# A change to a kernel

A Trainium2 kernel in Tile. Each change is traced through the code before it is run; then its result is given, and at the end why.

## The inputs

From the reference program:

~~~python
kernel_name = 'mk_xattn_ffn_d2_seqx_r8_ca89b7'
~~~

The reference program's inputs, by name, type and shape:

~~~text
x: float32 [64, 128, 128]
fside_BxSxS_0: float32 [64, 128, 128]
ctx_1024: float32 [64, 120, 128]
L0_xattn_Wq: float32 [128, 128]
L0_xattn_bq: float32 [128]
L0_xattn_Wk: float32 [128, 128]
L0_xattn_bk: float32 [128]
L0_xattn_Wv: float32 [128, 128]
L0_xattn_bv: float32 [128]
L0_xattn_Wp: float32 [128, 128]
L0_xattn_bp: float32 [128]
L0_ffn_wqkv: float32 [24, 128]
L0_ffn_w1: float32 [8, 704, 128]
L0_ffn_w2: float32 [8, 128, 352]
L1_xattn_W_q: float32 [128, 128]
L1_xattn_b_q: float32 [128]
L1_xattn_W_k: float32 [128, 128]
L1_xattn_b_k: float32 [128]
L1_xattn_W_v: float32 [128, 128]
L1_xattn_b_v: float32 [128]
L1_xattn_W_o: float32 [128, 128]
L1_xattn_b_o: float32 [128]
L1_ffn_Wg: float32 [8, 128]
L1_ffn_bg: float32 [8]
L1_ffn_W1: float32 [8, 64, 128]
L1_ffn_W2: float32 [8, 128, 64]
~~~

## The kernel

This version passes the check below. Parts that the changes do not touch are left out, as marked.

~~~python
from contextlib import ExitStack
import concourse.bass as bass
import concourse.tile as tile
from concourse import mybir
from concourse.masks import make_identity
from concourse._compat import with_exitstack
F32 = mybir.dt.float32
I32 = mybir.dt.int32
AF = mybir.ActivationFunctionType
ALU = mybir.AluOpType
AX = mybir.AxisListType
PSUM = bass.MemoryType.PSUM
ET = mybir.EngineType
ORDERED = {ET.PE, ET.Activation, ET.DVE, ET.Pool}
B = 64
GB = 4
NG = B // GB
S = 128
D = 128
# ... lines 20 to 23 left out
KF = 128
KC = 120
E = 8
ROW = D + E
F = 352
NF = 3
TT = 256
CAP = B * S + TT
NTL = (2 * B * S + E * (TT - 1)) // TT
GA = 10
NA = (2 * GA * GB * S - E * (TT - 1)) // TT
R = 64
# ... lines 36 to 39 left out
def transformer_kernel(ctx, tc, a, out):
    nc = tc.nc
    const = ctx.enter_context(tc.tile_pool(name="const", bufs=1))
    resid = ctx.enter_context(tc.tile_pool(name="resid", bufs=1))
    xg = []
# ... lines 45 to 52 left out
    begin.enter_context(tc.manual_schedule(engines=ORDERED | {ET.SP}))
# ... lines 54 to 58 left out
    def load_const(name, shape, src):
        t = const.tile(shape, F32, name=f"c_{name}", tag=f"c_{name}")
        nc.sync.dma_start(t, src)
        return t
# ... lines 63 to 74 left out
    rows = ctx.enter_context(tc.tile_pool(name="rows", bufs=2))
    class Norm:
# ... lines 77 to 81 left out
        def stats(self, b):
            if self.n < 2:
                if b % GB == 0:
                    self.halves[b // GB] = stat.tile(
                        [S, GB, 6], F32, name=f"st{self.n}", tag=f"st{self.n}", bufs=3
                    )
                nc.vector.bn_stats(self.halves[b // GB][:, b % GB, :], xg[b // GB][:, b % GB, :])
                return
            st = stat.tile([S, 6], F32, name="st", tag="st")
            nc.vector.bn_stats(st, xg[b // GB][:, b % GB, :])
            nc.vector.bn_aggr(self.mv[:, b, :], st)
# ... lines 93 to 120 left out
        def roots(self, b0, b1):
            if self.n < 2:
                for g in range(b0 // GB, b1 // GB):
                    self.put_together(g)
                return
            r = self.rstd[:, b0:b1]
            nc.gpsimd.tensor_scalar(r, self.mv[:, b0:b1, 1], EPS, 1.0, ALU.add, ALU.mult)
            nc.gpsimd.tensor_tensor(r, r, power.to_broadcast([S, b1 - b0]), ALU.pow)
            nc.gpsimd.tensor_scalar(
                self.mv[:, b0:b1, 0], self.mv[:, b0:b1, 0], -1.0, 1.0, ALU.mult, ALU.mult
            )
        def normed(self, g, pool=rows, bufs=2, width=D, xn=None, js=range(GB)):
            if xn is None:
                xn = pool.tile([S, GB, width], F32, name="xn", tag="xn", bufs=bufs)
            for j in js:
                b = g * GB + j
                nc.gpsimd.tensor_scalar(
                    xn[:, j, :D], xg[g][:, j, :], self.mv[:, b, 0:1], self.rstd[:, b : b + 1],
                    ALU.add, ALU.mult,
                )
            return xn
# ... lines 142 to 145 left out
    norms = [Norm(n) for n in range(4)]
# ... lines 147 to 161 left out
    def keys_of(w, src, g, n0, pk):
        nc.tensor.matmul(
            pk[:, : GB * n0], lhsT=w["wk"], rhs=src.rearrange("d b k -> d (b k)"),
            start=True, stop=True,
        )
        for v in range(NV):
            nc.scalar.activation(
                K2[g % 2][:, v, :, 0:n0], pk[:, : GB * n0].rearrange("p (b k) -> p b k", b=GB),
                AF.Identity, bias=w["bk"][:, v : v + 1], scale=kmask[:, v : v + 1],
            )
# ... lines 172 to 185 left out
    def attention(layer, w, norm, first, aside):
# ... lines 187 to 190 left out
        with ExitStack() as es:
            work = es.enter_context(tc.tile_pool(name=f"work{layer}", bufs=2))
# ... lines 193 to 200 left out
            src, q4s, xnTs, ps_, pavs, pts, ots, normed = {}, {}, {}, {}, {}, {}, {}, {}
            def loads(g):
                n = KF if first else KC
                t = work.tile([D, GB, n], F32, name="kvT", tag="kvT")
# ... lines 205 to 220 left out
            def mtile():
                return banks.tile([128, 512], F32, name="bank", tag="bank")
# ... lines 223 to 338 left out
            def round_(ba, bc, rnd):
                one, two = ((0, 2), (1, 3)) if rnd % 2 == 0 else ((1, 3), (0, 2))
# ... lines 341 to 358 left out
            def values(b, v):
# ... lines 360 to 364 left out
                for i in range(2):
                    for c, (_, n) in enumerate(chunks):
# ... lines 367 to 373 left out
            def out1(b):
                ov = rows.tile([128, NV * S], F32, name="ov", tag="ov")
                nc.scalar.copy(ov, pavs.pop(b)[:, : NV * S])
                ots[b] = ov
            def out2(b):
                ov = ots.pop(b)
# ... lines 380 to 387 left out
                nc.vector.tensor_tensor(
                    o, pt[:, :, 0:HD], rs.unsqueeze(2).to_broadcast([S, H, HD]), ALU.mult
                )
                pts[b] = o
            def out3(b):
                pt = mtile()
                nc.tensor.transpose(pt[:, :S], pts.pop(b).rearrange("q h d -> q (h d)"), ident)
# ... lines 395 to 397 left out
            def out4(b):
                po = mtile()
                nc.tensor.matmul(po[:, :D], lhsT=oTs.pop(b), rhs=w["wo"], start=True, stop=True)
                pos_[b] = po
            def out5(b):
                xr = xg[b // GB][:, b % GB, :]
                nc.vector.tensor_tensor(xr, xr, pos_.pop(b)[:, :D], ALU.add)
                aside.made(b)
            def norm_of(g):
                if g < NG:
                    normed[g] = norm.normed(g)
                    biased(g)
            def biased(g):
                nc.gpsimd.tensor_tensor(
                    xg[g], xg[g], w["bo"].unsqueeze(1).to_broadcast([S, GB, D]), ALU.add
                )
            if first:
# ... lines 415 to 428 left out
            for it in range(B + 5):
                def on(back, *steps):
                    b = it - back
                    if 0 <= b < B:
                        for f in steps:
                            f(b)
                def rounds(*which):
                    ba = it if it < B else None
                    bc = it - 2 if 0 <= it - 2 < B else None
# ... lines 438 to 440 left out
                if first and it % GB == 2:
                    norm_of(it // GB + 2)
                if 2 <= it <= B + 1:
                    ps_[it - 2] = work.tile([128, nc_, 4, 512], F32, name="p", tag="p")
# ... lines 445 to 448 left out
                if first:
# ... lines 450 to 464 left out
                    aside.end(it, work, mtile)
                else:
                    on(3, *vals)
                    rounds(0, 1)
                    aside.piece(mtile)
                    if it < GB - 1:
                        prep_batch(it + 1)
                    prep(it, 0)
                    on(4, out3)
                    on(3, out2)
                    on(5, out4)
                    aside.call(it, mtile)
                    prep(it, 1)
# ... lines 478 to 488 stand in the diff
                    aside.fetch_for(it)
                    aside.call(it, mtile)
                ps_.pop(it - 3, None)
                yield
            aside.rest(mtile)
    QM = 2 * GB
    order = const.tile([128, E], F32, name="order")
    for e in range(E):
        nc.vector.memset(order[:, e : e + 1], float(E - e))
    class Router:
        def __init__(self, pool, layer, norm, nlog, wr, logits, chosen, xnT_of, parts, when=(8, 9)):
# ... lines 500 to 502 left out
            self.logits, self.chosen, self.xnT_of, self.parts = logits, chosen, xnT_of, parts
            self.lg, self.rows, self.mtile, self.t = {}, {}, None, -1
            self.done, self.last, self.probe = 0, [], None
            self.gens = [self.back(), self.front(), self.sent()]
            self.due = [0, 0, 0]
        def call(self, probe, mtile):
            self.mtile, self.probe = mtile, probe
            self.t += 1
            for k, gen in enumerate(self.gens):
                if self.due[k] <= self.t:
                    self.due[k] = next(gen, 1 << 30)
        def rest(self, mtile):
            self.mtile = mtile
            self.t = 1 << 20
            while min(self.due) < 1 << 30:
                self.call(None, mtile)
        def sent(self):
            while self.last or min(self.due[:2]) < 1 << 30:
                if self.last:
                    self.last.pop(0)(self.probe)
                yield self.t + (2 if self.t < 2 * B else 1)
        def front(self):
            for q, gs in enumerate(self.parts):
                for u, g in enumerate(gs):
                    made_at, at = self.when
                    yield 2 * (GB * g + made_at)
                    self.norm.roots(GB * g, GB * g + GB)
                    made = self.norm.normed(g, self.rp, 6, ROW)
                    yield 2 * (GB * g + at)
                    xnT = self.xnT_of(g)
                    self.norm.turned(made, self.mtile(), xnT)
                    yield 2 * (GB * g + at) + 1
# ... lines 535 to 539 left out
                    self.rows[q].append(made)
# ... lines 541 to 551 left out
        def back(self):
            for q, gs in enumerate(self.parts):
                while self.done <= q:
                    yield 0
                n = len(gs) * GB
                lg = self.lg.pop(q)[:, :n, :]
                l = []
                yield from self.logits(self, lg, n, l)
                yield from self.best(l[0], n, l)
                yield from self.chosen(self, gs[0] * GB, n, self.rows.pop(q), *l[1:])
        def tl(self, name, n, w=E):
            return self.rp.tile([S, QM, w], F32, name=name, tag=name)[:, :n, :]
        def best(self, lg, n, l):
            tl = self.tl
            def wide(x):
                return x.to_broadcast([S, n, E])
            order_b = order.unsqueeze(1).to_broadcast([S, n, E])
            def first_at(l, m, name):
                eq = tl("eq", n)
                nc.vector.tensor_tensor(eq, l, wide(m), ALU.is_equal)
                nc.vector.tensor_tensor(eq, eq, order_b, ALU.mult)
                at = tl("at", n, 1)
                nc.vector.tensor_reduce(at, eq, AX.X, ALU.max)
                one = tl(name, n)
                nc.vector.tensor_tensor(one, order_b, wide(at), ALU.is_equal)
                return one
            m1, m2 = tl("m1", n, 1), tl("m2", n, 1)
            nc.vector.tensor_reduce(m1, lg, AX.X, ALU.max)
# ... lines 580 to 583 left out
            nc.vector.tensor_scalar(cap, one1, -BIG, BIG / 2.0, ALU.mult, ALU.add)
            rest = tl("rest", n)
            nc.vector.tensor_tensor(rest, lg, cap, ALU.min)
            nc.vector.tensor_reduce(m2, rest, AX.X, ALU.max)
# ... lines 588 to 591 left out
            nc.vector.tensor_tensor(e2, m2, m1, ALU.subtract)
# ... lines 593 to 595 left out
        def shares(self, e2, n, of=1.0):
            s1, s2 = self.tl("s1", n, 1), self.tl("s2", n, 1)
            nc.vector.tensor_scalar(s1, e2, 1.0 / of, 1.0 / of, ALU.mult, ALU.add)
            nc.vector.reciprocal(s1, s1)
            nc.vector.tensor_tensor(s2, e2, s1, ALU.mult)
            return s1, s2
    def logits0(rt, mix, n, l):
        shape = [S, n, E, E]
        q = mix[:, :, 0:E].unsqueeze(3).to_broadcast(shape)
        k = mix[:, :, E : 2 * E].unsqueeze(2).to_broadcast(shape)
        v = mix[:, :, 2 * E : 3 * E].unsqueeze(2).to_broadcast(shape)
        p = rt.rp.tile([S, QM, E, E], F32, name="pp", tag="pp")[:, :n]
        r1, r2 = rt.tl("r1", n), rt.tl("r2", n)
        nc.gpsimd.tensor_tensor(p, q, k, ALU.mult)
        yield 0
        nc.vector.tensor_reduce(r1, p, AX.X, ALU.max)
        nc.gpsimd.tensor_tensor(p, p, r1.unsqueeze(3).to_broadcast(shape), ALU.subtract)
# ... lines 613 to 615 left out
        nc.vector.tensor_reduce(r1, p, AX.X, ALU.add)
        nc.gpsimd.tensor_tensor(p, p, v, ALU.mult)
        yield 0
        nc.vector.tensor_reduce(r2, p, AX.X, ALU.add)
        yield 0
        nc.vector.reciprocal(r1, r1)
        nc.vector.tensor_tensor(r2, r2, r1, ALU.mult)
        l.append(r2)
    def logits1(rt, lg, n, l):
        nc.vector.tensor_tensor(lg, lg, bg.unsqueeze(1).to_broadcast([S, n, E]), ALU.add)
        l.append(lg)
        yield 0
    hbm = ctx.enter_context(tc.tile_pool(name="hbm", bufs=1, space=bass.MemoryType.DRAM))
    xs = hbm.tile([E * CAP, ROW], F32, name="xs", tag="xs")
    ys = hbm.tile([NTL * TT, D], F32, name="ys", tag="ys")
    place = ctx.enter_context(tc.tile_pool(name="place", bufs=1))
    at = place.tile([S, B, 2], I32, name="at", tag="at")
    posns = place.tile([S, 2, B], F32, name="posns", tag="posns")
    chosen = place.tile([S, 2, B, E], F32, name="chosen", tag="chosen")
    spacer = place.tile([1, 1], F32, name="spacer", tag="spacer")
    zero = place.tile([S, 2, ROW], F32, name="zero", tag="zero")
    nc.vector.memset(zero, 0.0)
# ... lines 638 to 641 left out
    def behind(ins, earlier):
        for e in earlier:
            tc.add_manual_dep(ins.ins, e.ins.name, AFTER, reason="rows of one array")
    def scatter(probe, j, k, xn):
# ... lines 646 to 649 left out
        s = nc.gpsimd.indirect_dma_start(
            xs, bass.IndirectOffsetOnAxis(at[:, j, k : k + 1], 0), xn, None
        )
        if scatters:
            tc.declare_no_dep(s.ins, group="scatters", reason="rows of their own")
        behind(s, [scatters[-DEEP] if len(scatters) >= DEEP else spare[0]])
        tc.add_to_no_dep_group("scatters", s.ins)
        scatters.append(s)
    def dispatch(rt, q0, n, made, one1, one2, e2):
        m = rt.tl("m", n)
        nc.vector.tensor_tensor(m, one1, one2, ALU.add)
        two = [rt.tl(f"share{k}", n) for k in range(2)]
        for k, (one, share) in enumerate(zip((one1, one2), rt.shares(e2, n))):
            nc.gpsimd.tensor_copy(chosen[:, k, q0 : q0 + n, :], one)
            nc.gpsimd.tensor_tensor(two[k], one, share.to_broadcast([S, n, E]), ALU.mult)
        for u, xn in enumerate(made):
            part = slice(u * GB, u * GB + GB)
            nc.gpsimd.tensor_tensor(xn[:, :, D:], two[0][:, part, :], two[1][:, part, :], ALU.add)
        yield 0
        pm = rt.mtile()[:, : 2 * n * E].rearrange("p (u q e) -> p u q e", u=2, e=E)
        for u, w in enumerate((upper, ones)):
# ... lines 671 to 681 left out
        nc.vector.tensor_tensor_scan(
            sums[:, 1:], flat, zero[:, 0, : E * n], 0.0, ALU.add, ALU.add
# ... lines 684 to 687 left out
        nc.vector.tensor_tensor(start, filled[-1] if filled else first_row, low[:, :, 0], ALU.subtract)
        after = place.tile([S, E], F32, name=f"filled_{q0}", tag=f"filled_{q0}")
        nc.vector.tensor_tensor(after, start, high[:, :, n - 1], ALU.add)
        filled.append(after)
        yield 0
        row = rt.rp.tile([S, E, QM], F32, name="row", tag="row")[:, :, :n]
        nc.vector.tensor_tensor(row, low, counts[:, 0], ALU.add)
        nc.vector.tensor_tensor(row, row, start.unsqueeze(2).to_broadcast([S, E, n]), ALU.add)
        yield 0
        for k, one in enumerate((one1, one2)):
            nc.vector.tensor_tensor(one, one, row.rearrange("p e q -> p q e"), ALU.mult)
            pos = posns[:, k, q0 : q0 + n]
            nc.vector.tensor_reduce(pos, one, AX.X, ALU.add)
            nc.vector.tensor_copy(at[:, q0 : q0 + n, k], pos)
        for j in range(n):
            rt.last.append(lambda probe, j=j: [scatter(probe, q0 + j, k, made[j // GB][:, j % GB, :]) for k in range(2)])
    lists_ = ctx.enter_context(tc.tile_pool(name="lists", bufs=1))
    back = place.tile([S, B, 2], I32, name="back", tag="back")
# ... lines 706 to 711 stand in the diff
            skip_runtime_bounds_check_because="it is clamped where it is made",
        )
    def tiles_before(top, name, more):
        shape = [S, E, CAP // TT]
        count, nt = small(f"count_{name}", [S, E]), small(f"nt_{name}", [S, E])
        nc.vector.tensor_tensor(count, top, first_row, ALU.subtract)
        if not more:
            nc.vector.tensor_scalar(count, count, float(TT - 1), None, ALU.subtract)
        used = small("used", shape)
        nc.vector.tensor_tensor(
            used, count.unsqueeze(2).to_broadcast(shape), steps256.unsqueeze(1).to_broadcast(shape),
            ALU.is_gt,
        )
        nc.vector.tensor_reduce(nt, used, AX.X, ALU.add)
        return nt
    def summed(nt, name):
        begin = small(f"begin_{name}", [S, 1 + E])
        nc.vector.memset(begin[:, 0:1], 0.0)
        nc.vector.tensor_tensor_scan(begin[:, 1:], nt, zero[:, 0, :E], 0.0, ALU.add, ALU.add)
        return begin
    def tile_list(name, n, begin, off):
        shape = [1, n, E]
        ge = small(f"ge_{name}", shape)
        te, tr = small(f"te_{name}", [1, n]), small(f"tr_{name}", [1, n])
        none = small(f"none_{name}", [1, n])
        t = tiles[:, :n]
        nc.vector.tensor_tensor(
            ge, t.unsqueeze(2).to_broadcast(shape),
            begin[0:1, :E].unsqueeze(1).to_broadcast(shape), ALU.is_ge,
        )
        nc.vector.tensor_reduce(te, ge, AX.X, ALU.add)
        yield
        nc.vector.tensor_scalar(te, te, 1.0, None, ALU.subtract)
        nc.vector.tensor_tensor(ge, ge, off[0:1, :].unsqueeze(1).to_broadcast(shape), ALU.mult)
        yield
        nc.vector.tensor_reduce(tr, ge, AX.X, ALU.max)
        nc.vector.tensor_tensor(none, t, begin[0:1, E:].to_broadcast([1, n]), ALU.is_ge)
        nc.vector.tensor_scalar(none, none, float(E * CAP), None, ALU.mult)
        yield
        nc.vector.scalar_tensor_tensor(tr, t, float(TT), tr, ALU.mult, ALU.add)
        nc.vector.tensor_tensor(tr, tr, none, ALU.add)
        nc.vector.tensor_scalar(tr, tr, float(E * CAP - TT), None, ALU.min)
        yield
        te_i, tr_i = small(f"te_i_{name}", [1, n], I32), small(f"tr_i_{name}", [1, n], I32)
        nc.vector.tensor_copy(te_i, te)
# ... lines 757 to 762 stand in the diff
        nt = tiles_before(filled[GA // 2 - 1], "a", False)
        yield
        begin_a = summed(nt, "a")
        off = small("off_a", [S, E])
        nc.vector.scalar_tensor_tensor(off, begin_a[:, :E], -float(TT), first_row, ALU.mult, ALU.add)
        yield
        yield from tile_list("a", NA, begin_a, off)
        while len(filled) < NG // 2:
            yield
        top = filled[-1]
        nt = tiles_before(top, "b", True)
        yield
# ... lines 775 to 817 stand in the diff
                s = work.tile([128, GB, NS, S], F32, name="q4", tag="q4", bufs=3)
                return s.rearrange("p b s q -> p (b s q)")
# ... lines 820 to 829 stand in the diff
            x, y = (s[:, n + TT * k : n + TT * (k + 1)].rearrange("p (h d) -> p h d", h=2) for k in range(2))
            xT_of[t] = s[:, n + 2 * TT : n + 3 * TT]
            share = s[:, n + 3 * TT : n + 3 * TT + 2].rearrange("p (h d) -> p h d", h=2)
            first_ = scatters[2 * GA * GB - DEEP : 2 * GA * GB]
            assert len(first_) == DEEP
            for dst, src in ((x, xs[bass.ds(r, TT), :D]), (share, xs[bass.ds(r, TT), bass.ds(e + D, 1)])):
                f = nc.sync.dma_start(dst, src.rearrange("(h p) d -> p h d", p=S))
                if t < NA:
                    tc.declare_no_dep(f.ins, group="scatters", reason="rows of the first groups")
                    behind(f, first_)
                    tc.add_to_no_dep_group("scatters", f.ins)
                if dst is x:
                    nc.sync.dma_start(
                        w.rearrange("p c f -> p (c f)"),
                        a["w12"][bass.ds(e, 1)].rearrange("e p f -> p (e f)"),
                    )
            w_of[t], x_of[t], share_of[t], y_of[t] = w, x, share, y
        def zeros(e):
            r = value(TILES["top"][:, e : e + 1], E * CAP - TT)
            z = nc.sync.dma_start(xs[bass.ds(r, TT)].rearrange("(h p) d -> p h d", p=S), zero)
            tc.declare_no_dep(z.ins, group="scatters", reason="rows of no token")
            tc.add_to_no_dep_group("scatters", z.ins)
        def turn(t):
            x = x_of.pop(t)
            pt = mtile()[:, :TT]
# ... lines 855 to 857 left out
        def hidden(t):
            w, xT = w_of[t], xT_of.pop(t)
            p = work.tile([128, 2, 4, 512], F32, name="p", tag="p").rearrange("p c a n -> p (c a n)")
            hT = p[:, : NF * TT].rearrange("p (c t) -> p c t", c=NF)
            for c in range(NF):
# ... lines 863 to 867 left out
                sa = p[:, (NF + c) * TT : (NF + c + 1) * TT]
                nc.scalar.activation(sa, ph[:, 0, :], AF.Silu)
                nc.vector.tensor_tensor(hT[:, c, :], sa, ph[:, 1, :], ALU.mult)
            hT_of[t] = hT
        def project(t):
            w, hT = w_of.pop(t), hT_of.pop(t)
            po = mtile()[:, : 2 * D].rearrange("p (h d) -> p h d", h=2)
            for h in range(2):
                for c in range(NF):
                    nc.tensor.matmul(
                        po[:, h, :], lhsT=hT[:, c, h * S : (h + 1) * S], rhs=w[:, c, 256:],
                        start=(c == 0), stop=(c == NF - 1),
                    )
# ... lines 881 to 888 stand in the diff
                for _ in range(2):
# ... lines 890 to 905 stand in the diff
            yield
        yield
        fetch(2)
        turn(0)
        for t in range(NTL):
            if t + 1 < NTL:
                turn(t + 1)
            hidden(t)
            if t:
                project(t - 1)
# ... lines 916 to 923 stand in the diff
            yield
        project(NTL - 1)
    class Ahead:
        def ahead(self, it):
            for b in range(*((4, 8), (8, 12), (12, 13), (13, 14))[it] if it < 4 else (it + 10, it + 11)):
                if b < B:
                    self.lead(b)
    class Aside0(Ahead):
        def __init__(self):
            parts = [(2 * k, 2 * k + 1) for k in range(NG // 2)]
            self.steps, self.probe = lists(), None
            self.router = Router(rp, 0, norms[1], 3 * E, wr0, logits0, dispatch, self.xnT_of, parts)
        def xnT_of(self, g):
            return self.router.rp.tile([D, GB * S], F32, name="xnT", tag="xnT", bufs=1)
        def lead(self, b):
            norms[0].stats(b)
            if b % GB == GB - 1:
                norms[0].roots(b + 1 - GB, b + 1)
        def begin(self):
            self.xn = rows.tile([S, GB, D], F32, name="xn", tag="xn", bufs=2)
            norms[0].alone(0, 1, self.xn)
            norms[0].alone(1, GB, self.xn)
        def normed(self, j):
            return self.xn
        def made(self, b):
            norms[1].stats(b)
        def call(self, it, mtile):
# ... lines 951 to 956 stand in the diff
                next(self.tiles)
        def rest(self, mtile):
            for _ in self.tiles:
                pass
    rp = ctx.enter_context(tc.tile_pool(name="route", bufs=1))
    wr0 = const.tile([D, 3 * E], F32, name="c_wqkvT", tag="c_wqkvT")
    aside0 = Aside0()
    steps = attention(0, l0, norms[0], True, aside0)
    next(steps)
    l0.update(attention_weights("a0_", ("wq", "bq")))
    hmask = load_const("hmask", [128, NS], a["hmask"])
    next(steps)
    l0.update(attention_weights("a0_", ("wv", "bv")))
    smask = load_const("smask", [128, NV], a["smask"])
    load_x(1)
    next(steps)
    l0.update(attention_weights("a0_", ("wo", "bo")))
# ... lines 974 to 976 left out
    upper = load_const("upper", [128, 128], a["upper"])
    ones = load_const("ones", [128, 128], a["ones"])
    first_row = load_row("first_row", E)
    spare.append(
        nc.sync.dma_start(xs[E * CAP - TT :].rearrange("(h p) d -> p h d", p=S), zero)
    )
    aside0.begin()
    zeros_and_ones(VS[1][0])
    next(steps)
    begin.close()
    for g in range(4, NG):
        load_x(g)
    l1 = attention_weights("a1_")
# ... lines 990 to 997 stand in the diff
        for _ in range(B - 2):
            next(steps)
    with tc.manual_schedule(engines=ORDERED | {ET.SP}):
        for _ in steps:
# ... lines 1002 to 1008 stand in the diff
                nc.gpsimd.memset(t, 0.0)
                self.gates.append(t)
            parts = [(2 * k, 2 * k + 1) for k in range(GA // 2)] + [(g,) for g in range(GA, NG)]
            self.router = Router(
                rp, 1, norms[3], E, wr1, logits1, self.weigh, self.xnT_of, parts, (8.5, 9.5)
            )
            self.work = self.experts()
        def fetch(self, n):
            for b in range(self.b, min(self.b + n, B)):
                if b % 2 == 0:
                    self.got[b // 2] = self.pool.tile([S, 2, 2, D], F32, name="yb", tag="yb", bufs=5)
                y = self.got[b // 2]
                for k in range(2):
                    nc.gpsimd.indirect_dma_start(
                        y[:, k, b % 2, :], None, ys,
                        bass.IndirectOffsetOnAxis(back[:, b, k : k + 1], 0),
                    )
            self.b = min(self.b + n, B)
        def lead(self, b):
            if b % 2 == 0:
                j, y = b % GB, self.got.pop(b // 2)
                x = xg[b // GB][:, j : j + 2, :]
# ... lines 1031 to 1052 stand in the diff
        def weigh(self, rt, q0, n, made, one1, one2, e2):
            t = self.gates[0]
            self.gates.reverse()
            for one, s in zip((one1, one2), rt.shares(e2, n, 2.0)):
                nc.vector.tensor_tensor(one, one, s.to_broadcast([S, n, E]), ALU.mult)
            nc.vector.tensor_tensor(t[:, :n, :E], one1, one2, ALU.add)
            for u in range(n // GB):
                self.ready.append((q0 // GB + u, t[:, u * GB : u * GB + GB, :]))
            yield 0
        def experts(self):
            for g in range(NG):
                while not self.ready:
                    yield
                of, gates = self.ready.pop(0)
# ... lines 1067 to 1071 left out
                xnT = self.xnTs.pop(g)
# ... lines 1073 to 1080 left out
                pg = [self.mtile().rearrange("p (c t) -> p c t", c=4) for _ in range(GB)]
                for c in range(4):
                    for j in range(GB):
                        r = slice(32 * j, 32 * j + 32)
# ... lines 1085 to 1087 left out
                for j in range(GB):
                    h = hT[:, :, j * S : (j + 1) * S]
                    nc.vector.tensor_tensor(h, h, pg[j], ALU.mult)
                yield
                for j0 in range(0, GB, 2):
# ... lines 1093 to 1099 left out
                    x = xg[g][:, j0 : j0 + 2, :]
                    nc.vector.tensor_tensor(x, x, po, ALU.add)
                    if j0:
                        nc.sync.dma_start(
                            out[g * GB : (g + 1) * GB].rearrange("b p d -> p b d"), xg[g]
                        )
                    yield
        def call(self, it, mtile):
            self.router.call(None, mtile)
        def piece(self, mtile):
            self.mtile = mtile
            next(self.work, None)
        def rest(self, mtile):
            self.mtile = mtile
            while next(self.work, self) is not self:
                for _ in range(3):
# ... lines 1116 to 1125 stand in the diff
def _laid_out(inp):
    import numpy as np
    A = {k: np.asarray(v) for k, v in inp.items()}
    def moved(w):
        w = w.reshape(-1, NV, 4, 2 * HD)[:, ::-1]
        return w.transpose(0, 2, 1, 3).reshape(-1, D)
    heads = np.arange(D).reshape(4, NV, 2, HD)
    hm, km, sm = (np.zeros((D, n), np.float32) for n in (NS, NV, NV))
    for v in range(NV):
        km[heads[:, 1 - v].ravel(), v] = 1.0
        sm[np.arange(4) * 32 + 16 * v, v] = 1.0
# ... lines 1137 to 1142 left out
    k = moved(c.reshape(B * KC, D)).reshape(B, KC, 1, D)
    o["ctx_k"] = np.where(km.T > 0, k, sm.T).transpose(3, 2, 0, 1)
    v = np.zeros((B, KC, H // 2, 2, 32), np.float32)
    for i in range(2):
        v[:, :, :, i, 16 * i : 16 * i + HD] = c.reshape(B, KC, H // 2, 2, HD)[:, :, :, i]
        v[:, :, :, i, 16 * i + HD] = 1.0
    o["ctx_v"] = v.reshape(B, KC, H * 32).transpose(1, 0, 2)
    o["hmask"], o["kmask"], o["smask"] = hm, km, sm
    for p, l, names, tr in (
        ("a0_", "L0_xattn_", ("Wq", "bq", "Wk", "bk", "Wv", "bv", "Wp", "bp"), False),
        ("a1_", "L1_xattn_", ("W_q", "b_q", "W_k", "b_k", "W_v", "b_v", "W_o", "b_o"), True),
    ):
        wq, bq, wk, bk, wv, bv, wo, bo = (A[l + n] for n in names)
        if tr:
            wq, wk, wv, wo = wq.T, wk.T, wv.T, wo.T
        o[p + "wq"], o[p + "wk"] = moved(wq), moved(wk)
        o[p + "bq"] = np.where(hm > 0, moved(bq).T, np.float32(0.0))
        o[p + "bk"] = np.where(km > 0, moved(bk).T, sm)
        o[p + "wv"], o[p + "bv"] = wv, bv
        o[p + "wo"], o[p + "bo"] = wo, bo
    o["wqkvT"] = A["L0_ffn_wqkv"].T
    w1 = np.zeros((E, D, 2, NF * 128), np.float32)
    w1[..., :F] = A["L0_ffn_w1"].reshape(E, 2, F, D).transpose(0, 3, 1, 2)
    w2 = np.zeros((E, NF * 128, D), np.float32)
    w2[:, :F] = A["L0_ffn_w2"].transpose(0, 2, 1)
    w12 = np.concatenate(
        [w1.reshape(E, D, 2, NF, 128).transpose(0, 1, 3, 2, 4).reshape(E, D, NF, 256),
         w2.reshape(E, NF, 128, D).transpose(0, 2, 1, 3)], axis=3,
    )
    o["w12"] = w12.reshape(E, D, NF * 384)
    o["upper"] = np.triu(np.ones((128, 128), np.float32), 1)
    o["ones"] = np.ones((128, 128), np.float32)
    o["steps256"] = np.arange(CAP // TT, dtype=np.float32) * TT
    t = np.zeros((4, 32, 4, 2, 64), np.float32)
# ... lines 1177 to 1183 stand in the diff
    o["lw1T"] = A["L1_ffn_W1"].transpose(2, 0, 1).reshape(D, E * R)
    o["lw2T"] = A["L1_ffn_W2"].transpose(0, 2, 1).reshape(E * R, D)
    return {k: np.ascontiguousarray(v) for k, v in o.items()}
def kernel(**inputs):
    import concourse.bacc as _bacc
    from concourse.bass_utils import run_bass_kernel_spmd as _run
    nc = _bacc.Bacc("TRN2", target_bir_lowering=False, num_devices=1)
    arrays, args = {}, {}
    for name, v in _laid_out(inputs).items():
        arrays[f"in_{name}"] = v
        args[name] = nc.dram_tensor(
            f"in_{name}", v.shape, mybir.dt.from_np(v.dtype), kind="ExternalInput"
        ).ap()
    out = nc.dram_tensor("out_x", (B, S, D), F32, kind="ExternalOutput").ap()
# ... lines 1198 to 1201 left out
~~~

## The check

Each version is built for the chip and then run in the instruction-level simulator with its race detector on. The run must end, and the outputs must be finite and agree with the reference within bounds. A version can fail by a data race, a semaphore race, a deadlock, NaN or inf, wrong values, a read of memory that it has not written, or a refusal by the build. The simulator fills memory that was never written with NaN and refuses most reads of bytes that still belong to an earlier tile. Tile gives a tile its slot at its first write; tiles of one tag take their slots in the order in which the code first writes them, while other ready work may be reordered; a deadlock over slots is found when the kernel is built. The race detector takes semaphore waits and drains, with what follows from them, as order. Queue order serves between TensorE's matmuls and transposes, except in the row-tile case below; on another engine it does not order a compute instruction's write after an earlier compute instruction's read, whatever the distance. It also counts as data races, when nothing orders them, two engines on one PSUM bank and 32-partition quadrant, reads included; two matmuls from different row tiles of one tiling mode into one bank and quadrant; and two Pool instructions in which different Q7 cores both read or both write the same 16 partitions, the cores being counted from each operand's start partition. A wait on an engine's compute instruction covers its earlier compute instructions. Most reads of SBUF or PSUM bytes last written under another tensor's name are refused, padding included.

## Change 1, to the kernel above

~~~diff
--- before.py
+++ after.py
@@ -478,11 +478,10 @@
                     on(1, shift)
                     on(5, out5)
                     aside.ahead(it)
-                    if it == GB - 1 or it > GB and it % GB == 1:
+                    if it > GB and it % GB == 1:
                         norm_of(it // GB + 1)
-                    if it == 1:
-                        biased(0)
                     if it == GB - 1:
+                        normed[1] = READY[1]
                         prep_x(1)
                         prep_q(1, 0)
                         prep_q(1, 1)
@@ -706,6 +705,9 @@
     def small(name, shape, dt=F32):
         return lists_.tile(shape, dt, name=name, tag=name)
     TILES = {}
+    U = CAP // TT
+    ROUND = 1.5 * 2**23
+    row_number = lists_.tile([128, 1], F32, name="row_number", tag="row_number")
     def value(ap, most):
         return nc.values_load(
             ap, engines=(ET.SP,), min_val=0, max_val=most,
@@ -757,6 +759,41 @@
         nc.vector.tensor_copy(tr_i, tr)
         TILES[name] = te_i, tr_i
         yield
+    def tile_list_by_number(s, n):
+        shape = [S, U, E]
+        u = steps256.unsqueeze(2).to_broadcast(shape)
+        one, at_ = small("one", shape), small("used", [S, E, U])
+        one_, at_ = (t.rearrange("p a b -> p (a b)") for t in (one, at_))
+        at = at_.rearrange("p (u e) -> p u e", e=E)
+        s256, n256 = small("s256", [S, E]), small("n256", [S, E])
+        nc.vector.tensor_scalar(s256, s, float(TT), None, ALU.mult)
+        nc.vector.tensor_scalar(n256, n, float(TT), None, ALU.mult)
+        nc.vector.tensor_tensor(one, u, s256.unsqueeze(1).to_broadcast(shape), ALU.is_ge)
+        yield
+        nc.vector.tensor_tensor(at, n256.unsqueeze(1).to_broadcast(shape), u, ALU.is_gt)
+        nc.vector.tensor_tensor(one, one, at, ALU.mult)
+        yield
+        nothing = zero.rearrange("p h d -> p (h d)")[:, : U * E]
+        nc.vector.tensor_tensor_scan(at_, one_, nothing, 0.0, ALU.add, ALU.add)
+        nc.vector.tensor_tensor(at_, at_, one_, ALU.mult)
+        yield
+        nc.vector.tensor_scalar(at_, at_, row_number[:, 0:1], None, ALU.is_equal)
+        te, tr = small("te_b", [S, 1]), small("tr_b", [S, 1])
+        te_i, tr_i = small("te_i_b", [S, 1], I32), small("tr_i_b", [S, 1], I32)
+        yield
+        nc.vector.tensor_tensor(one, at, order.unsqueeze(1).to_broadcast(shape), ALU.mult)
+        nc.vector.tensor_reduce(te, one_, AX.X, ALU.add)
+        yield
+        nc.vector.tensor_tensor(one, at, u, ALU.mult)
+        nc.vector.tensor_reduce(tr, one_, AX.X, ALU.add)
+        yield
+        nc.vector.tensor_scalar(te, te, -1.0, float(E), ALU.mult, ALU.add)
+        nc.vector.scalar_tensor_tensor(tr, te, float(CAP), tr, ALU.mult, ALU.add)
+        nc.vector.tensor_scalar(tr, tr, float(E * CAP - TT), None, ALU.min)
+        nc.vector.tensor_scalar(te, te, float(E - 1), None, ALU.min)
+        nc.vector.tensor_copy(te_i, te)
+        nc.vector.tensor_copy(tr_i, tr)
+        TILES["b"] = te_i, tr_i
     def lists():
         while len(filled) < GA // 2:
             yield
@@ -775,43 +812,56 @@
         in_a, cut = small("in_a", [S, E]), small("cut", [S, 1 + E])
         nc.vector.tensor_scalar(cut, begin_a, float(NA), None, ALU.min)
         nc.vector.tensor_tensor(in_a, cut[:, 1:], cut[:, :E], ALU.subtract)
-        nc.vector.tensor_tensor(nt, nt, in_a, ALU.subtract)
-        begin_b = summed(nt, "b")
-        yield
-        off, two = small("off_b", [S, E]), small("two", [S, E])
-        nc.vector.tensor_tensor(two, in_a, begin_b[:, :E], ALU.subtract)
-        nc.vector.scalar_tensor_tensor(off, two, float(TT), first_row, ALU.mult, ALU.add)
+        yield
         top_i = small("top_i", [1, E], I32)
         nc.vector.tensor_copy(top_i, top[0:1, :])
         TILES["top"] = top_i
-        yield
-        yield from tile_list("b", NTL - NA, begin_b, off)
-        first, more, move = small("first", [S, E]), small("more", [S, E]), small("move", [S, E])
+        yield from tile_list_by_number(in_a, nt)
+        first, move = small("first", [S, E]), small("move", [S, E])
         nc.vector.scalar_tensor_tensor(first, in_a, float(TT), first_row, ALU.mult, ALU.add)
         nc.vector.scalar_tensor_tensor(move, begin_a[:, :E], float(TT), first_row, ALU.mult, ALU.subtract)
-        nc.vector.tensor_tensor(more, two, begin_a[:, :E], ALU.add)
-        nc.vector.tensor_scalar(more, more, float(NA), -float(TT), ALU.subtract, ALU.mult)
+        wide = [S, B, E]
         for k in range(2):
-            got = []
-            for n, col in enumerate((first, move, more)):
+            got, pos = [], posns[:, k]
+            for n, col in enumerate((first, move, order)):
                 yield
-                prod, by = small("prod", [S, B, E]), small(f"by_{n}", [S, B])
-                nc.vector.tensor_tensor(
-                    prod, chosen[:, k], col.unsqueeze(1).to_broadcast([S, B, E]), ALU.mult
-                )
+                prod, by = small("prod", wide), small(f"by_{n}", [S, B])
+                nc.vector.tensor_tensor(prod, chosen[:, k], col.unsqueeze(1).to_broadcast(wide), ALU.mult)
                 yield
                 nc.vector.tensor_reduce(by, prod, AX.X, ALU.add)
                 got.append(by)
             yield
-            at_, move_, more_ = got
-            nc.vector.tensor_tensor(at_, posns[:, k], at_, ALU.is_ge)
-            nc.vector.tensor_tensor(more_, more_, at_, ALU.mult)
-            nc.vector.tensor_tensor(move_, move_, more_, ALU.add)
-            nc.vector.tensor_tensor(back[:, :, k], move_, posns[:, k], ALU.add)
+            at_, move_, o = got
+            hi, u, prod = small("hi", [S, B]), small("u", [S, B]), small("prod", wide)
+            nc.vector.tensor_scalar(hi, pos, 1.0 / TT, (TT - 1) / 2.0 / TT, ALU.mult, ALU.subtract)
+            nc.vector.tensor_scalar(hi, hi, ROUND, None, ALU.add)
+            nc.vector.tensor_scalar(hi, hi, ROUND, None, ALU.subtract)
+            yield
+            nc.vector.scalar_tensor_tensor(u, o, float(U), hi, ALU.mult, ALU.add)
+            nc.vector.tensor_scalar(u, u, float(U * E), None, ALU.subtract)
+            nc.vector.tensor_tensor(
+                prod, order.unsqueeze(1).to_broadcast(wide), o.unsqueeze(2).to_broadcast(wide), ALU.is_gt
+            )
+            yield
+            nc.vector.tensor_tensor(prod, prod, u.unsqueeze(2).to_broadcast(wide), ALU.add)
+            nc.vector.tensor_tensor(prod, prod, in_a.unsqueeze(1).to_broadcast(wide), ALU.max)
+            yield
+            nc.vector.tensor_tensor(prod, prod, nt.unsqueeze(1).to_broadcast(wide), ALU.min)
+            nc.vector.tensor_reduce(u, prod, AX.X, ALU.add)
+            yield
+            nc.vector.tensor_tensor(u, u, hi, ALU.subtract)
+            nc.vector.scalar_tensor_tensor(u, u, float(TT), pos, ALU.mult, ALU.add)
+            nc.vector.tensor_tensor(move_, move_, pos, ALU.add)
+            nc.vector.tensor_tensor(at_, pos, at_, ALU.is_ge)
+            yield
+            nc.vector.tensor_tensor(u, u, move_, ALU.subtract)
+            nc.vector.tensor_tensor(u, u, at_, ALU.mult)
+            nc.vector.tensor_tensor(back[:, :, k], u, move_, ALU.add)
     SLOTS = 5
+    READY = []
     def tile_stage(work, mtile):
         w_of, x_of, xT_of, hT_of, share_of, y_of = {}, {}, {}, {}, {}, {}
-        probes = [None]
+        probes, written, groups, ybs = [None], [], set(), []
         zeros_left = list(range(E))
         def slot(t):
             if t % SLOTS < 3:
@@ -820,10 +870,10 @@
             s = work.tile([128, GB, H // 2, 2, 32], F32, name="vc", tag="vc")
             return s.rearrange("p b h i w -> p (b h i w)")
         def fetch(t):
-            name, u = ("a", t) if t < NA else ("b", t - NA)
-            te_i, tr_i = TILES[name]
-            e = value(te_i[:, u : u + 1], E - 1)
-            r = value(tr_i[:, u : u + 1], E * CAP - TT)
+            te_i, tr_i = TILES["a" if t < NA else "b"]
+            u = (slice(0, 1), slice(t, t + 1)) if t < NA else (slice(t - NA, t - NA + 1), slice(0, 1))
+            e = value(te_i[u], E - 1)
+            r = value(tr_i[u], E * CAP - TT)
             s = slot(t)
             n = NF * 3 * 128
             w = s[:, :n].rearrange("p (c f) -> p c f", c=NF)
@@ -881,8 +931,49 @@
             y, share = y_of.pop(t), share_of.pop(t)
             for h in range(2):
                 nc.vector.tensor_scalar(y[:, h, :], po[:, h, :], share[:, h, :], None, ALU.mult)
-            nc.sync.dma_start(ys[t * TT : (t + 1) * TT].rearrange("(h p) d -> p h d", p=S), y)
+            w = nc.sync.dma_start(ys[t * TT : (t + 1) * TT].rearrange("(h p) d -> p h d", p=S), y)
+            if "reads" in groups:
+                tc.declare_no_dep(w.ins, group="reads", reason="other tiles")
+            if t >= NA:
+                tc.add_to_no_dep_group("writes", w.ins)
+            written.append(w)
             probes.append(y[0:1, 0, 0:1])
+        def first_results(t):
+            u, step = divmod(t - NA - E - 1, E)
+            if not 0 <= u < 4:
+                return
+            if step == 0:
+                y = work.tile([D, GB, KF], F32, name="kvT", tag="kvT")
+                y = y.rearrange("d b k -> d (b k)").rearrange("p (k b d) -> p k b d", k=2, b=2)
+                ybs.append(y)
+                needed = written[NA : NA + E * (u + 1)]
+                for b in range(2):
+                    for k in range(2):
+                        g = nc.gpsimd.indirect_dma_start(
+                            y[:, k, b, :], None, ys,
+                            bass.IndirectOffsetOnAxis(back[:, 2 * u + b, k : k + 1], 0),
+                        )
+                        tc.declare_no_dep(g.ins, group="writes", reason="other tiles")
+                        behind(g, needed)
+                        groups.add("reads")
+                        tc.add_to_no_dep_group("reads", g.ins)
+            elif step == 1:
+                y = ybs.pop()
+                x = xg[u // 2][:, 2 * u % GB : 2 * u % GB + 2, :]
+                for k in range(2):
+                    nc.gpsimd.tensor_tensor(x, x, y[:, k], ALU.add)
+            elif step == 2:
+                for b in range(2):
+                    norms[2].stats(2 * u + b)
+            elif step == 3 and u % 2:
+                g = u // 2
+                norms[2].roots(g * GB, g * GB + GB)
+                READY.append(norms[2].normed(g))
+            elif step == 4 and u % 2:
+                g = u // 2
+                nc.gpsimd.tensor_tensor(
+                    xg[g], xg[g], l1["bo"].unsqueeze(1).to_broadcast([S, GB, D]), ALU.add
+                )
         def between(t):
             rt = aside0.router
             if min(rt.due) < 1 << 30:
@@ -890,16 +981,21 @@
                     rt.call(probes[-1], mtile)
             elif zeros_left and "top" in TILES:
                 zeros(zeros_left.pop(0))
-            next(aside0.steps, None)
+            for _ in range(2 if "b" in TILES else 1):
+                next(aside0.steps, None)
+            if t == NA + E:
+                for _ in aside0.steps:
+                    pass
+            first_results(t)
             if t == NA:
                 kvT = work.tile([D, GB, KF], F32, name="kvT", tag="kvT")
                 kvT = kvT.rearrange("d b k -> d (b k)")[:, : GB * KC]
                 kvT = kvT.rearrange("d (b k) -> d b k", b=GB)
                 nc.sync.dma_start(kvT, a["ctxT"][:, 0:GB, :])
                 probes[0] = kvT
+            if t == NA + 4:
+                keys_of(l1, probes[0], 0, KC, mtile())
             if t == NA + 6:
-                keys_of(l1, probes[0], 0, KC, mtile())
-            if t == NA + 10:
                 values_of(l1, probes[0], 0, KC, mtile())
         for t in range(2):
             fetch(t)
@@ -916,8 +1012,8 @@
             if t + 3 < NTL:
                 if t + 3 == NA:
                     assert len(filled) == NG // 2 and not zeros_left
-                    for _ in aside0.steps:
-                        pass
+                    while "b" not in TILES:
+                        next(aside0.steps)
                 fetch(t + 3)
             if t > 2:
                 between(t)
@@ -951,6 +1047,11 @@
             self.router.call(self.probe, mtile)
             next(self.steps, None)
         def end(self, it, work, mtile):
+            for t in range(2 * (it - GB), 2 * (it - GB) + 2):
+                if 0 <= t < NTL:
+                    nc.sync.dma_start(
+                        ys[t * TT : (t + 1) * TT].rearrange("(h p) d -> p h d", p=S), zero[:, :, :D]
+                    )
             if it == B - 2:
                 self.tiles = tile_stage(work, mtile)
             if it >= B - 2:
@@ -990,8 +1091,9 @@
     wr1 = load_const("wgT", [D, E], a["wgT"])
     bg = load_row("bg", E)
     lw1 = load_const("lw1T", [D, E * R], a["lw1T"])
+    nc.sync.dma_start(row_number, a["row_number"])
     steps256 = load_row("steps256", CAP // TT)
-    tiles = load_const("tiles", [1, NTL], a["tiles"])
+    tiles = load_const("tiles", [1, NA], a["tiles"])
     select = load_const("select", [128, 4, 128], a["select"])
     lw2 = load_const("lw2T", [128, 4, D], a["lw2T"].rearrange("(c p) d -> p c d", p=128))
     with tc.manual_schedule(engines=ORDERED):
@@ -1002,7 +1104,7 @@
             pass
     class Aside1:
         def __init__(self, pool):
-            self.pool, self.got, self.b, self.xn = pool, {}, 0, None
+            self.pool, self.got, self.b, self.xn = pool, {}, 2 * GB, READY[0]
             self.xnTs, self.gates, self.ready = {}, [], []
             for k in range(2):
                 t = pool.tile([S, QM, 32], F32, name=f"gates_{k}", tag=f"gates_{k}")
@@ -1031,22 +1133,18 @@
                 for k in range(2):
                     nc.gpsimd.tensor_tensor(x, x, y[:, k], ALU.add)
             norms[2].stats(b)
-            if b < GB:
-                if b % 2:
-                    norms[2].roots(b - 1, b + 1)
-                    self.xn = norms[2].normed(0, xn=self.xn, js=(b % GB - 1, b % GB))
-            elif b % GB == GB - 1:
+            if b % GB == GB - 1:
                 norms[2].roots(b + 1 - GB, b + 1)
         def normed(self, j):
             return self.xn
         def made(self, b):
             norms[3].stats(b)
         def ahead(self, it):
-            for b in ((2, 3), (), (4, 5), (6, 7), (8, 9), (10, 11))[it] if it < 6 else (it + 6,):
+            for b in ((), (8,), (9,), (10,), (11,), ())[it] if it < 6 else (it + 6,):
                 if b < B:
                     self.lead(b)
         def fetch_for(self, it):
-            self.fetch(2 if it < 5 else 1)
+            self.fetch(2 if it == 0 else 1)
         def xnT_of(self, g):
             self.xnTs[g] = self.pool.tile([D, GB * S], F32, name="xnT", tag="xnT", bufs=4)
             return self.xnTs[g]
@@ -1116,10 +1214,6 @@
                     self.router.call(None, mtile)
     with ExitStack() as es:
         aside1 = Aside1(es.enter_context(tc.tile_pool(name="yb", bufs=1)))
-        aside1.fetch(3)
-        aside1.lead(0)
-        aside1.lead(1)
-        aside1.fetch(1)
         with tc.manual_schedule(engines=ORDERED):
             for _ in attention(1, l1, norms[2], False, aside1):
                 pass
@@ -1177,7 +1271,8 @@
     for e in range(E):
         t[:, e, e // 2, e % 2, :] = 1.0
     o["select"] = t.reshape(128, 4, 128)
-    o["tiles"] = np.arange(NTL, dtype=np.float32).reshape(1, -1)
+    o["tiles"] = np.arange(NA, dtype=np.float32).reshape(1, -1)
+    o["row_number"] = np.arange(1, 129, dtype=np.float32).reshape(-1, 1)
     o["first_row"] = np.arange(E, dtype=np.float32) * CAP
     o["wgT"] = A["L1_ffn_Wg"].T
     o["bg"] = A["L1_ffn_bg"]
~~~

### Trace

**1. Hunks in order.**
- H1: layer-1 loop drops `norm_of(1)` at `it == GB-1` and `biased(0)`; sets `normed[1] = READY[1]`.
- H2: `U = 33`, `ROUND`, new tile `row_number` [128,1] in `lists_`.
- H3: `tile_list_by_number`; tags `one`, `used`, `te_b`, `tr_b`, `te_i_b`, `tr_i_b` as [S,1].
- H4: `lists()` uses it; new formula for `back`; `READY`, `written`, `groups`, `ybs`.
- H5: `fetch` indexes b-tiles by partition `t-NA`.
- H6: `ys` writes join no-dep groups; `first_results` gathers from `ys` into tag `kvT`, updates `xg[0..1]`, `norms[2]`, tag `xn`.
- H7: `between` steps faster, drains at `NA+E`; `keys_of`/`values_of` move to `NA+4`/`NA+6`.
- H8: drain only until `"b" in TILES`.
- H9: `end` zero-fills `ys`.
- H10: loads `row_number`; `tiles` is [1,NA].
- H11–H13: `Aside1` starts at `b = 8`, `xn = READY[0]`; new lead and fetch schedule; prologue removed.
- H14: host arrays.

**2. Constants.** CAP = 8448, U = 33. NTL = (16384+2040)//256 = 71. NA = (10240−2040)//256 = 32. There are 39 b-tiles. ROW = 136, so `zero` flattens to 272 ≥ U·E = 264.

**3. The list by number.** `one[u,e] = in_a[e] ≤ u < nt[e]`. The scan times `one_` numbers the b-tiles 1, 2, … in u-major order. Partition p matches number p+1. `te = 8 − order[e] = e`, and `tr = e·CAP + 256u`. With no match `te = 8`; `tr` clamps to E·CAP−TT and `te` to 7. `at_` is a new `used` tile of 264 elements, written through `at` before any read. `top − first_row > 256u` gives `nt`; with `more` true it counts partial tiles.

**4. The `back` formula.** `hi = round(pos/256 − 127.5/256)`: pos%256 = 0 gives −0.498 → 0, and 255 gives +0.498 → 0, so `hi = pos//256 = 33e + u`. Then `o·33 + hi − 264 = u`. `is_gt(order[e'], o)` is 1 for e' < e. The sum of clamp(u+[e'<e], in_a, nt) equals Σin_a plus the b-tiles before (u,e). Is Σin_a = 32? The first 10 groups hold 10240 rows; full tiles number at least 8200/256, so at least 33 (whole number), and `cut` caps at NA, so the sum is 32. Then `(sum − hi)·256 + pos = tile·256 + pos%256`. All values are exact in fp32. Closed.

**5. Partition operands in `fetch`.** `te_i[t-NA : t-NA+1, 0:1]` goes to `values_load` on SP from partitions 0..38. The Trainium skill does not say what start partitions a register load allows. It is a sequencer load, not a 32-aligned engine operand; all 128 partitions are written by `tensor_copy`. A small build risk remains.

**6. `row_number`.** The DMA is traced before the `for _ in range(B - 2)` loop. `tile_list_by_number` needs `len(filled) == 8`, far later. The pointer scalar starts at partition 0, as does `at_`.

**7. Zero-fill of `ys`.** it = 4 gives t = 0, 1; it = 39 gives t = 70 (71 refused by `t < NTL`). All 71 tiles are written before `tile_stage` starts at it = 62. `project(0)`'s write follows with Tile's WAW wait, since no group is declared for it. An early gather over the whole of `ys` therefore reads no unwritten bytes.

**8. When `first_results` fires.** `t − 41`: u=0 at t=41..48, u=1 at 49..56, u=2 at 57..64, u=3 at 65..70 with steps 0–5. `READY[0]` comes at t=52, `READY[1]` at t=68; the biases at 53 and 69. `between(40)` drains `aside0.steps`, so `back` is complete before t=41. At `between(t)` the list `written` holds tiles 0..t−1. At t=41 it holds 0..40 and `needed = written[32:40]`; at t=65 it holds 0..64 and `needed = written[32:64]`. All exist.

**9. Do the needed tiles cover the rows gathered?** Batches 0..2u+1 are dispatched in row order: `low` counts earlier batches, and part 0 begins at `first_row`. Batches 0–1 put at most 256 rows on an expert, so tile index 0; batches 0..2u+1 reach tile index at most u. A b-tile (u',e) with u' ≤ u has number below E·(u+1). Values are right on any data. a-tile writes (t < 32) are in no "writes" group, so the gather keeps its RAW wait on them.

**10. The race question on `ys`.** The gather's source operand is the whole `ys`. The gather at t=41 is declared free of "writes", which holds w32..w40, and is put behind w32..w39. w40 is unordered against it. Later writes (w41 on) are declared free of "reads". Real addresses are disjoint by step 9. Does the detector go by real rows? The passing code gives evidence from its own lines: scatters into whole `xs` run unordered within group "scatters", and `fetch` reads `xs` behind only `first_` while later scatters land. That passes only if the detector judges indirect DMAs by the rows touched or honours the declarations; either reading also covers these gathers. For w41: `"reads" in groups` is true after t=41, and `project(41)` runs at t=42. For w40 (project at t=41, before `between(41)`), no reads group exists yet. Order of declarations is sound.

One more edge: does dropping the "writes" edge lose the wait on the zero-fill or a-writes? If the tracker kept only the last writer per region, each tile's last writer is its project write, or the zero-fill for unwritten tiles, which is kept. For a-tiles w0..w31 are the last writers and are kept.

**11. Tag `kvT`, bufs 2.** At t=32 the context tile (`probes[0]`) takes a slot; it is read at t=36 and 38, and `probes[0]` is never a probe again since `probes[-1]` has grown. y tiles come at 41, 49, 57, 65, each fully written (k,b: 4×128 = 512) and read one step later. No slot cycle.

**12. Tag `xn`, bufs 2, in `rows`.** `READY[0]` and `READY[1]` hold both slots until layer 1 reads them. Layer 0's `xn` tiles are released long before. In layer 1 the next `norm_of(2)` is at it = 5; `READY[0]` is read by `prep_batch` up to it = 2, `READY[1]` by `prep_x(1)` at it = 3. No deadlock. The router's `xn` uses pool `rp`.

**13. Pool neighbours.** Gather → add → `stats` (DVE) → `roots` → `normed` → bias, all on 128 partitions from 0 under Tile's waits. The bias on `xg[g]` follows `normed(g)` and the stats, as `norm_of` does. Is `xg[0..1]` still needed by layer 0? `norms[1].normed` for those groups ran early; `out5` for them too. The add in `lead` matches step 1 of `first_results`. `norms[2].n = 2` uses `bn_aggr` into `mv`; `roots` negates each column once: groups 0, 1 here, b=11 onward in `lead`.

**14. Layer-1 schedule.** `fetch_for`: it=0 gives 8, 9; then one per trip, so after trip `it` batches up to it+9. `ahead` precedes `fetch_for`: it=1 `lead(8)` needs 8, 9 (done); it=3 `lead(10)` needs 11, fetched at it=2; it=4 `lead(11)` gives `roots(8,12)` before `norm_of(2)` at it=5. it=6 `lead(12)` needs 13, fetched at it=4. it=9 `lead(15)` precedes `norm_of(3)` in the same trip. Live `yb` tiles stay within 5.

**15. The assert at t+3 = NA.** It is unchanged; faster stepping starts only once "b" exists. `TILES["top"]` is still set just after `filled` is complete, one yield earlier or equal. The moved `keys_of`/`values_of` overwrite K2/V of parity 0 within the tile stage, after layer 0's attention; the bodies are partly left out.

**16. Space.** New tags: `one` 1056 B, `hi`, `u` 256 B each, a few small ones; `used`, `prod` are shared, and `ge_b` and others go. Growth is about 1 KiB; the total cannot be formed.

**17. Forecast.** No certain fault was found. The riskiest new access is the early gather from `ys` beside unordered b-tile writes; `behind(g, needed)` with the bound of step 9 is meant to close it. Lesser risks: a race report on `ys`, then a build refusal over space or the partition load. A pass is expected.

Verdict before the run: it passes the check (chance of passing: 62 in 100).

### Result

The version passed the check. It also gave the right result on a Trainium2 chip.

## Why change 1 passed

A near version failed with a data race:

~~~text
RaceCondition: Single-core race (core 0)
READ(ys_133) without proper synchronization with prior op WRITE(ys_133) that updates DMAHW2_49 to 592, but this READ only waited on DMAHW2_49 >= 576. Both are SDMA packets (numbered per (queue, engine) ring, over the whole run, in the order their producers registered them): prior is packets on HWDGE queue of SP (qSPDynamicHW) engines 0,1,2,3,4,5,6,7,8,9,10,11,12,13,14,15 (#290 on engine 0); current is packet #128 on SWDGE queue 0 (qPoolDynamic) engine 0: different DMA queues, and nothing but a waited semaphore orders packets across queues. Remedy: wait the earlier DMA's semaphore before issuin [cut]
[cut]
~~~

From that version to this one:

~~~diff
--- before.py
+++ after.py
@@ -935,6 +935,6 @@
             if "reads" in groups:
                 tc.declare_no_dep(w.ins, group="reads", reason="other tiles")
-            groups.add("writes")
-            tc.add_to_no_dep_group("writes", w.ins)
+            if t >= NA:
+                tc.add_to_no_dep_group("writes", w.ins)
             written.append(w)
             probes.append(y[0:1, 0, 0:1])
@@ -947,5 +947,5 @@
                 y = y.rearrange("d b k -> d (b k)").rearrange("p (k b d) -> p k b d", k=2, b=2)
                 ybs.append(y)
-                last = written[: NA + E * (u + 1)][-SLOTS:]
+                needed = written[NA : NA + E * (u + 1)]
                 for b in range(2):
                     for k in range(2):
@@ -955,5 +955,5 @@
                         )
                         tc.declare_no_dep(g.ins, group="writes", reason="other tiles")
-                        behind(g, last)
+                        behind(g, needed)
                         groups.add("reads")
                         tc.add_to_no_dep_group("reads", g.ins)
~~~

The weak point is the early gather in `first_results`: it reads `ys` while `project` is still writing it, with the "writes" edges declared away. Two lines bear on its order. `if t >= NA` leaves the a-tile writes out of the group, so Tile keeps the gather's wait on them. `behind(g, needed)` with `written[NA : NA + E * (u + 1)]` asks for a wait on every b-tile that batches 0..2u+1 can reach. Those batches put at most 256(u+1) rows on one expert, so tile index at most u, and the u-major numbering places such tiles below `NA + E * (u + 1)`.

The near version put every write in the group and passed only the last `SLOTS` to `behind`: tiles 35..39 at u = 0. Tiles 0..34 had no edge of their own. The message shows a read on `qPoolDynamic` that waited on `DMAHW2_49 >= 576`, one increment of 16 short of the write's 592 on `qSPDynamicHW`. It does not name the tile; likely an a-tile or an early b-tile outside those five.

The rule stands in the message: only a waited semaphore orders packets across queues. The Trainium skill, "DMA: Bandwidth & Descriptors", states that HWDGE completion is not FIFO per issuing engine; its case is a later DMA on fewer engines than the earlier one. The write in the message ran on all 16 engines, so that case does not show that a chip would have read stale rows here. The near version on a chip: not run.

The trace in hindsight. Steps 9 and 10 decided it: the kept waits on a-tile writes. Step 12 stands. Step 15, "one yield earlier or equal", holds as equal: one yield follows `nt`, one follows `in_a`, and before the change one followed `begin_b`, so the count is two in both versions. False: step 16, "Growth is about 1 KiB". The new tiles (`one` 1056 B, `hi` and `u` 256 B each, a few small ones) take less than what goes: `ge_b` 1248 B, five [1, 39] tiles of 156 B, four small tiles and 156 B of `tiles`, so the space shrinks. Steps 9, 10, 12, 13 and 15 rested on left-out lines (`low` in `dispatch`, `DEEP` and `AFTER`, `prep_batch`, `prep_x`, `values_of`). The result settles the partition load of step 5, the space of step 16 and the unordered write of tile 40.

To carry over. Where a change declares away the dependency between an indirect gather and a stream of DMA writes, list every write whose rows the gather can reach and check that each is covered by a wait. In the near version, with every write in the group, the declared-away edges left a write unordered for the race detector.
